# A change to a kernel

A Trainium2 kernel in raw Bass. Each change is traced through the code before it is run; then its result is given, and at the end why.

## The inputs

From the reference program:

~~~python
kernel_name = 'mk_macaron_d1_jaxref_r4_58a9b8'
_drawn_inputs = setup_inputs
def setup_inputs(seed: int=0):
    np.random.seed(seed)
    _w = jnp.asarray
    def _L0_attn_setup():
        import jax, jax.numpy as jnp
        import numpy as np
        B, S, D, H = (4, 2048, 256, 16)
        DH = D // H
        key = jax.random.key(seed)
        ks = jax.random.split(key, 11)
        sc = 0.02
        return {'x': jax.random.normal(ks[0], (B, S, D), dtype=jnp.float32), 'Wp': jax.random.normal(ks[1], (D, D), dtype=jnp.float32) * sc, 'bp': jnp.zeros((D,), dtype=jnp.float32), 'Wq': jax.random.normal(ks[2], (D, D), dtype=jnp.float32) * sc, 'bq': jnp.zeros((D,), dtype=jnp.float32), 'Wk': jax.random.normal(ks[3], (D, D), dtype=jnp.float32) * sc, 'bk': jnp.zeros((D,), dtype=jnp.float32), 'Wv': jax.random.normal(ks[4], (D, D), dtype=jnp.float32) * sc, 'bv': jnp.zeros((D,), dtype=jnp.float32), 'Wo': jax.random.normal(ks[5], (D, D), dtype=jnp.float32) * sc, 'bo': jnp.zeros((D,), dtype=jnp.float32)}
    _L0_attn_in = _L0_attn_setup()
    def _L0_ffn_setup():
        import jax, jax.numpy as jnp
        import numpy as np
        B, S, D = (4, 512, 256)
        O = 256
        E = 8
        K = 2
        key = jax.random.key(seed)
        k1, k2, k3, k4, k5 = jax.random.split(key, 5)
        scale = 1.0 / np.sqrt(D)
        x = jax.random.normal(k1, (B, S, D), dtype=jnp.float32)
        We = jax.random.uniform(k2, (E, D, O), dtype=jnp.float32, minval=-scale, maxval=scale)
        be = jax.random.uniform(k3, (E, O), dtype=jnp.float32, minval=-scale, maxval=scale)
        Wg = jax.random.uniform(k4, (D, E), dtype=jnp.float32, minval=-scale, maxval=scale)
        bg = jax.random.uniform(k5, (E,), dtype=jnp.float32, minval=-scale, maxval=scale)
        return {'x': x, 'We': We, 'be': be, 'Wg': Wg, 'bg': bg}
    _L0_ffn_in = _L0_ffn_setup()
    _d = {'L0_attn_x': _L0_attn_in['x'], 'L0_attn_Wp': _L0_attn_in['Wp'], 'L0_attn_bp': _L0_attn_in['bp'], 'L0_attn_Wq': _L0_attn_in['Wq'], 'L0_attn_bq': _L0_attn_in['bq'], 'L0_attn_Wk': _L0_attn_in['Wk'], 'L0_attn_bk': _L0_attn_in['bk'], 'L0_attn_Wv': _L0_attn_in['Wv'], 'L0_attn_bv': _L0_attn_in['bv'], 'L0_attn_Wo': _L0_attn_in['Wo'], 'L0_attn_bo': _L0_attn_in['bo'], 'L0_ffn_We': _L0_ffn_in['We'], 'L0_ffn_be': _L0_ffn_in['be'], 'L0_ffn_Wg': _L0_ffn_in['Wg'], 'L0_ffn_bg': _L0_ffn_in['bg']}
    _x0 = _d['L0_attn_x']
    _d['L0_attn_x'] = jax.random.normal(jax.random.fold_in(jax.random.key(seed), 1), (4, 2048, 256), dtype=_x0.dtype)
    del _x0
    return _d
def setup_inputs(seed=0):
    import zlib
    import numpy as np
    out = dict(_drawn_inputs(seed))
    spreads = {'L0_attn_bp': (0.0, 0.381),
     'L0_attn_bq': (0.0, 2.0),
     'L0_attn_bk': (0.0, 2.0),
     'L0_attn_bv': (0.0, 0.1),
     'L0_attn_bo': (0.0, 0.1)}
    factors = {'L0_attn_Wq': 22.068, 'L0_attn_Wk': 8.0}
    for name, (base, spread) in spreads.items():
        noise = np.random.default_rng([zlib.crc32(name.encode()), seed]).standard_normal(out[name].shape)
        drawn = base * np.exp(spread * noise) if base else spread * noise
        out[name] = jnp.asarray(drawn.astype(out[name].dtype))
    for name, factor in factors.items():
        out[name] = (out[name] * factor).astype(out[name].dtype)
    return out
~~~

## The kernel

This version passes the check below. Parts that the changes do not touch are left out, as marked.

~~~python
import concourse.bass as bass
from concourse import mybir
from contextlib import ExitStack
INPUTS = ["L0_attn_x", "L0_attn_Wp", "L0_attn_bp", "L0_attn_Wq", "L0_attn_bq", "L0_attn_Wk", "L0_attn_bk",
          "L0_attn_Wv", "L0_attn_bv", "L0_attn_Wo", "L0_attn_bo", "L0_ffn_We", "L0_ffn_be", "L0_ffn_Wg", "L0_ffn_bg"]
B, S, D, H, E = 4, 2048, 256, 16, 8
DH = D // H
PART = 128
TILES = B * S // PART
ROWS = S // TILES
KB = D // PART
PAIRS = TILES // 2
GROUPS = TILES // 2
BANK = 512
EPS = 1e-5
LOWEST_STEP, LAST_STEP = -1, GROUPS + 3
GATE_OPS = 14
RSTD_OPS = 4
ATTN_OPS = 16
MOVES = 2 * B
RESIDUAL_SUMS = 3
class Step:
    def __init__(self, const, reg=None):
        self.const, self.reg = const, reg
    def __add__(self, k):
        return Step(self.const + k, self.reg)
    def __sub__(self, k):
        return Step(self.const - k, self.reg)
    @property
    def slot(self):
        return self.const % 2
    def within(self, count):
        return self.reg is not None or 0 <= self.const < count
    def times(self, per, plus=0):
        value = per * self.const + plus
        return value if self.reg is None else self.reg * (2 * per) + value
def await_(eng, sem, value):
    if not isinstance(value, int) or value > 0:
        eng.wait_ge(sem, value)
def run_steps(eng, body):
    for s in range(LOWEST_STEP, LAST_STEP + 1):
        body(Step(s))
def build(nc, x, Wp, bp, Wq, bq, Wk, bk, Wv, bv, Wo, bo, We, be, Wg, bg, out):
    f32, f32r, u32 = mybir.dt.float32, mybir.dt.float32r, mybir.dt.uint32
    ACT, ALU, AX = mybir.ActivationFunctionType, mybir.AluOpType, mybir.AxisListType
    FFN1, FFN2 = 0, 1
    NF = 2
    LN1, LN2, LN3 = range(3)
    TA, TB, TO, TD = range(4)
    T_OF_LN = {LN1: TA, LN2: TB, LN3: TD}
    T_OF_FFN = {FFN1: TA, FFN2: TD}
    with ExitStack() as ctx:
        def sb(name, shape, dt=f32):
            return ctx.enter_context(nc.sbuf_tensor(name, shape, dt))
        def pb(name):
            return ctx.enter_context(nc.psum_tensor(name, [PART, BANK], f32))
        def sem(name):
            return ctx.enter_context(nc.semaphore(name))
# ... lines 59 to 123 left out
        mix_bank = [pb(f"mix_bank{b}") for b in range(2)]
        t_bank = {TO: tr_bank[0], TB: tr_bank[0], TA: tr_bank[1], TD: tr_bank[1]}
        flat_bank, logit_bank = tr_bank[1][0:NF * 2 * E, 0:2 * PART], tr_bank[1][:, 2 * PART:4 * PART]
        gateT_bank, proj_bank = tr_bank[0], tr_bank[1]
# ... lines 128 to 142 left out
        hi_done = [sem(f"hi_done{i}") for i in range(4)]
        lo_done = [sem(f"lo_done{i}") for i in range(4)]
        flat_done, flat_copied = sem("flat_done"), sem("flat_copied")
        logits_done, gate_ops, second_done = sem("logits_done"), sem("gate_ops"), sem("second_done")
        gateT_done, gateT_copied = sem("gateT_done"), sem("gateT_copied")
        bias_done = [sem(f"bias_done{f}") for f in range(NF)]
        bias_copied = [sem(f"bias_copied{f}") for f in range(NF)]
# ... lines 150 to 163 left out
        def gates_of(s):
            return slice(0 if (s + 1).within(PAIRS) else 2, 4 if (s - 4).within(GROUPS) else 2)
        def gate_round(f, n):
            return n if f == FFN1 else n + 5
        @block.sync
        def _(sp):
# ... lines 170 to 177 left out
            def body(s):
                if s.reg is None and s.const == 1:
                    for moved, source, done, value, arrived in (
                            (moved_qk[:], qk[:, 0:2], qk_copied, 2, qk_moved),
# ... lines 182 to 190 left out
                if a.within(GROUPS):
                    sp.wait_ge(sum_done[FFN2], a.times(2 * RESIDUAL_SUMS, 2 * RESIDUAL_SUMS))
                    if a.reg is None and a.const == GROUPS - 1:
                        sp.dma_start(out_tiles[:, TILES - 1, :], y[:, a.slot, 0, :]).then_inc(y_stored[a.slot], 16)
                        for b in range(B):
# ... lines 196 to 211 left out
        def _(pool):
# ... lines 213 to 233 left out
            for f in range(NF):
                pool.dma_start(bg_col[2 * E * f:2 * E * f + E, 0:1], bg.rearrange("(e o) -> e o", o=1)).then_inc(small_loaded, 16)
            def rstd_step(ln, n):
                done = rstd_done[ln]
                def after(k):
                    pool.wait_ge(done, n.times(RSTD_OPS, k))
                pool.wait_ge(stat_done[ln], n.times(4, 4))
                await_(pool, normed_done[ln], n.times(2))
                nc.gpsimd.tensor_tensor(var_eps[:, ln], mean_var[:, ln, :, 1], eps[:], ALU.add).then_inc(done, 1)
                nc.gpsimd.tensor_tensor(minus_mean[:, ln], mean_var[:, ln, :, 0], minus_one[:], ALU.mult).then_inc(done, 1)
                after(1)
                nc.gpsimd.tensor_tensor(rstd[:, ln], var_eps[:, ln], minus_half[:], ALU.pow).then_inc(done, 1)
                after(3)
                nc.gpsimd.tensor_tensor(shift[:, ln], minus_mean[:, ln], rstd[:, ln], ALU.mult).then_inc(done, 1)
            def base_step(f, n):
                if f == FFN1:
                    await_x(pool, n)
                else:
                    pool.wait_ge(x2_done, n.times(1, 1))
                pool.wait_ge(bias_copied[f], n.times(1, 1))
                await_(pool, sum_done[f], n.times(2 * RESIDUAL_SUMS))
                nc.gpsimd.tensor_tensor(base[:, f], (x_in if f == FFN1 else x2)[:, n.slot], bias_sum[:, f],
                                        ALU.add).then_inc(base_done[f], 1)
            def sum_step(f, n, t):
                done, first = sum_done[f], n.times(2 * RESIDUAL_SUMS, RESIDUAL_SUMS * t)
                pool.wait_ge(chain_done[f], n.times(8, 4 * t + 4))
                pool.wait_ge(scaled_done[f], n.times(4, 2 * t + 2))
                nc.gpsimd.tensor_tensor(chain_sum[:, f, t], chain_sum[:, f, t], scaled[:, f, t, 1], ALU.add).then_inc(done, 1)
                pool.wait_ge(done, n.times(2 * RESIDUAL_SUMS, RESIDUAL_SUMS * t + 1))
                pool.wait_ge(base_done[f], n.times(1, 1))
                nc.gpsimd.tensor_tensor(pool_sum[:, f, t], chain_sum[:, f, t, 0], base[:, f, t], ALU.add).then_inc(done, 1)
                pool.wait_ge(done, n.times(2 * RESIDUAL_SUMS, RESIDUAL_SUMS * t + 2))
                if f == FFN1:
                    await_(pool, normed_done[LN2], (n - 1).times(2))
                else:
                    await_(pool, y_stored[n.slot], n.times(8, -8 * n.slot))
                nc.gpsimd.tensor_tensor((x1 if f == FFN1 else y)[:, n.slot, t], pool_sum[:, f, t], chain_sum[:, f, t, 1],
                                        ALU.add).then_inc(done, 1)
            def x1_bo_step(n):
                if n.reg is None and n.const == 0:
                    pool.wait_ge(setup_dve, 7)
                await_(pool, x2_done, (n - 1).times(1))
                if n.reg is None and n.const in (2, PAIRS):
                    pool.wait_ge(x1_bo_moved, 16 * MOVES)
                if n.reg is None and n.const == PAIRS:
                    nc.gpsimd.tensor_copy(x1_bo[:, 0:2, :], moved_x1_bo[:]).then_inc(x1_bo_done, 1)
                    return
                pool.wait_ge(sum_done[FFN1], n.times(2 * RESIDUAL_SUMS, 2 * RESIDUAL_SUMS))
                nc.gpsimd.tensor_tensor(x1_bo[:, 2 * n.slot:2 * n.slot + 2, :], x1[:, n.slot],
                                        bo_all[:].unsqueeze(1).to_broadcast([PART, 2, D]), ALU.add).then_inc(x1_bo_done, 1)
            rstd_step(LN1, Step(0))
            def gather_step(n, s):
                if n.const == 2:
                    pool.wait_ge(rows_set, 1)
                await_(pool, base_done[FFN1], (s + 1).times(1, 1))
                for t in range(2):
                    j = 2 * n.const + t
                    nc.gpsimd.indirect_dma_start(
                        out=x_in[:, n.slot, t, :], out_offset=None, in_=x_rows[:, :],
                        in_offset=bass.IndirectOffsetOnAxis(ap=x_row[:, j:j + 1], axis=0)).then_inc(x_gathered[n.slot], 16)
            def fill_body(s):
                if s.const >= 0:
                    sum_step(FFN1, s, 0)
                rstd_step(LN1, s + 2)
                if s.const >= 0:
                    sum_step(FFN1, s, 1)
                    rstd_step(LN2, s)
                base_step(FFN1, s + 1)
                gather_step(s + 3, s)
                if s.const >= 1:
                    x1_bo_step(s - 1)
                if s.const == 3:
                    rstd_step(LN3, s - 3)
            def body(s):
                if s.const < 4:
                    fill_body(s)
                    return
                if s.within(PAIRS):
                    sum_step(FFN1, s, 0)
                    sum_step(FFN1, s, 1)
                    rstd_step(LN2, s)
                if (s - 4).within(GROUPS):
                    base_step(FFN2, s - 4)
                if (s - 3).within(GROUPS):
                    rstd_step(LN3, s - 3)
                if (s - 1).within(PAIRS + 1):
                    x1_bo_step(s - 1)
                if (s + 2).within(PAIRS):
                    rstd_step(LN1, s + 2)
                if (s + 1).within(PAIRS):
                    base_step(FFN1, s + 1)
                if (s - 4).within(GROUPS):
                    sum_step(FFN2, s - 4, 0)
                    sum_step(FFN2, s - 4, 1)
                if (s + 3).within(PAIRS):
                    gather_step(s + 3, s)
            run_steps(pool, body)
        @block.scalar
        def _(act):
# ... lines 333 to 337 left out
            nc.scalar.copy(wo_hi[:], tr_bank[0][:, :].rearrange("p (k n) -> p k n", k=KB)).then_inc(setup_act, 1)
            def hi_step(i, n):
                act.wait_ge(T_done[i], n.times(1, 1))
                if i in (TA, TD):
                    await_(act, bank_full[FFN1 if i == TA else FFN2], (n - 1).times(8))
                elif i == TB:
                    await_(act, v_done, n.times(1))
                else:
                    await_(act, proj_done, n.times(1))
                nc.scalar.copy(halves(i, n)[0][:].rearrange("p t k n -> p (t k n)"), t_bank[i][:, :]).then_inc(hi_done[i], 1)
# ... lines 348 to 351 left out
            def second_step(g, cs):
                act.wait_ge(gate_ops, g.times(GATE_OPS, 4))
                nc.scalar.activation(second[:, cs], margin[:, cs], ACT.Exp).then_inc(second_done, 1)
            def gateT_step(g):
                act.wait_ge(gateT_done, g.times(1, 1))
                await_(act, bias_done[FFN1], min(g.const, PAIRS) if g.reg is None else g.times(1))
                await_(act, bias_done[FFN2], (g - 5).times(1))
                nc.scalar.copy(gateT[:], gateT_bank[:, 0:PART]).then_inc(gateT_copied, 1)
            def normalise_step(ln, n):
                source = {LN1: x_in, LN2: x1, LN3: x2}[ln]
                act.wait_ge(rstd_done[ln], n.times(RSTD_OPS, RSTD_OPS))
                await_(act, T_done[T_OF_LN[ln]], n.times(1))
                for t in range(2):
                    nc.scalar.activation(normed[:, ln, t], source[:, n.slot, t], ACT.Identity,
                                         scale=rstd[:, ln, t:t + 1], bias=shift[:, ln, t:t + 1]).then_inc(normed_done[ln], 1)
            def bias_step(f, n):
                act.wait_ge(bias_done[f], n.times(1, 1))
                await_(act, base_done[f], n.times(1))
                nc.scalar.copy(bias_sum[:, f].rearrange("p t n -> p (t n)"), bias_bank[f][:, :]).then_inc(bias_copied[f], 1)
            def scale_step(f, n, t, parts=(0, 1)):
                act.wait_ge(gate_ops, gate_round(f, n).times(GATE_OPS, 12))
                for half in parts:
                    b = 2 * half
                    if half == 0:
                        await_(act, chain_done[f], (n - 1).times(8, 4 * t + 2))
                    else:
                        await_(act, sum_done[f], (n - 1).times(2 * RESIDUAL_SUMS, RESIDUAL_SUMS * t + 1))
                    act.wait_ge(bank_full[f], n.times(8, 4 * t + b + 1))
                    for j in range(2):
                        e = 2 * b + j
                        last = nc.scalar.activation(scaled[:, f, t, half, j], ffn_bank[b][:, j * D:(j + 1) * D],
                                                    ACT.Copy, scale=gate[:, 2 * f + t, e:e + 1])
                    last.then_inc(scaled_done[f], 1)
            def seed_step(n):
                if n.const == 0:
                    act.wait_ge(bias_set, 1)
                    act.wait_ge(setup_dve, 7)
                readers = [(bias_copied[FFN1], n.const + 2) if (n + 1).within(PAIRS) else (v_copied, n.const),
                           (bias_copied[FFN2], n.const - 3) if (n - 4).within(GROUPS) else (qk_copied, 2 * n.const)]
                for t, (read, value) in enumerate(readers):
                    await_(act, read, value)
                    nc.scalar.copy(mix_bank[t][:, :], bqkv[:, 0:2 * D]).then_inc(qk_seeded, 1)
            def qk_step(n, t):
                await_(act, attn_ops, (n - 2).times(ATTN_OPS, 3))
                if n.reg is None and n.const in (2, PAIRS):
                    act.wait_ge(qk_moved, 16 * MOVES)
                if n.reg is None and n.const == PAIRS:
                    nc.scalar.copy(qk[:, t], moved_qk[:, t]).then_inc(qk_copied, 1)
                    return
                act.wait_ge(qk_done, n.times(2, t + 1))
                nc.scalar.copy(qk[:, 2 * n.slot + t].rearrange("p w n -> p (w n)"), mix_bank[t][:, :]).then_inc(qk_copied, 1)
            def v_step(n):
                await_(act, attn_ops, (n - 2).times(ATTN_OPS, 14))
                if n.reg is None and n.const in (2, PAIRS):
                    act.wait_ge(v_moved, 16 * MOVES)
                if n.reg is None and n.const == PAIRS:
                    nc.scalar.copy(v[:, 0:2, :], moved_v[:]).then_inc(v_copied, 1)
                    return
                act.wait_ge(v_done, n.times(1, 1))
                nc.scalar.copy(v[:, 2 * n.slot:2 * n.slot + 2, :].rearrange("p t n -> p (t n)"),
                               mix_bank[0][:, :]).then_inc(v_copied, 1)
            def exp_step(a):
                act.wait_ge(attn_ops, a.times(ATTN_OPS, 7))
                await_(act, attn_ops, (a - 1).times(ATTN_OPS, 14))
                nc.scalar.activation(prob[:], score[:], ACT.Exp, scale=DH ** -0.5).then_inc(exp_done, 1)
            normalise_step(LN1, Step(0))
            for k in range(KB):
                act.wait_ge(we_loaded[k], 16)
# ... lines 420 to 426 left out
            for k in range(KB):
                nc.scalar.copy(wqkv_hi[:, k, 0:2 * D], ffn_bank[2 * k][:, :])
                nc.scalar.copy(wqkv_hi[:, k, 2 * D:3 * D], ffn_bank[2 * k + 1][:, 0:D]).then_inc(setup_act, 1)
            hi_step(TA, Step(0))
            act.wait_ge(setup_pe, 4)
            nc.scalar.copy(bv_wide[:], tr_bank[0][:, 0:KB * PART].rearrange("p (k n) -> p k n", k=KB)).then_inc(setup_act, 1)
            def body(s):
                ffn1, ffn2 = s.within(PAIRS), (s - 4).within(GROUPS)
                drains = s.reg is None and s.const >= PAIRS - 1
                if s.const < 4:
                    fill_body(s)
                    return
                if s.const == 4:
                    scale_step(FFN1, s, 0, (1,))
                    scale_step(FFN1, s, 1, (0,))
                    hi_step(TA, s + 1)
                    hi_step(TB, s - 1)
                    normalise_step(LN3, s - 4)
                    exp_step(s - 3)
                    scale_step(FFN1, s, 1, (1,))
                    qk_step(s - 1, 0)
                    qk_step(s - 1, 1)
                    hi_step(TD, s - 4)
                    v_step(s - 1)
                elif ffn1:
                    scale_step(FFN1, s, 0)
                    if (s + 1).within(PAIRS):
                        hi_step(TA, s + 1)
                    scale_step(FFN1, s, 1)
                flat_step(s + 1)
                if (s - 3).within(GROUPS):
                    hi_step(TO, s - 3)
                if (s - 1).within(PAIRS + 1) and s.const > 4:
                    qk_step(s - 1, 0)
# ... lines 461 to 465 left out
                if ffn2:
                    bias_step(FFN2, s - 4)
                if (s + 1).within(PAIRS):
                    bias_step(FFN1, s + 1)
                if s.within(PAIRS):
                    normalise_step(LN2, s)
                    seed_step(s)
                if ffn2:
                    scale_step(FFN2, s - 4, 0)
                if (s - 3).within(GROUPS):
                    normalise_step(LN3, s - 3)
                if (s - 3).within(GROUPS) and drains:
                    hi_step(TD, s - 3)
                if (s + 2).within(PAIRS):
                    normalise_step(LN1, s + 2)
                if (s - 2).within(GROUPS):
                    exp_step(s - 2)
                if ffn2:
                    scale_step(FFN2, s - 4, 1)
                if (s - 3).within(GROUPS) and not drains:
                    hi_step(TD, s - 3)
                if ffn1:
                    hi_step(TB, s)
            def fill_body(s):
                if s.const >= 0:
                    scale_step(FFN1, s, 0, (1,))
                    hi_step(TA, s + 1)
                if s.const >= 1:
                    hi_step(TB, s - 1)
                if s.const == 3:
                    exp_step(s - 3)
                if s.const >= 0:
                    scale_step(FFN1, s, 1)
                flat_step(s + 1)
                if s.const >= 1:
                    qk_step(s - 1, 0)
                second_step(s + 1, gates_of(s))
                normalise_step(LN1, s + 2)
                if s.const >= 1:
                    qk_step(s - 1, 1)
                    v_step(s - 1)
                scale_step(FFN1, s + 1, 0, (0,))
                if s.const == 3:
                    hi_step(TO, s - 3)
                gateT_step(s + 1)
                if s.const >= 0:
                    normalise_step(LN2, s)
                bias_step(FFN1, s + 1)
                if s.const >= 0:
                    seed_step(s)
            run_steps(act, body)
        @block.vector
        def _(dve):
            def stats_step(ln, n):
                source = {LN1: x_in, LN2: x1, LN3: x2}[ln]
                if ln == LN1:
                    await_x(dve, n)
                for t in range(2):
                    if ln == LN2:
                        dve.wait_ge(sum_done[FFN1], n.times(2 * RESIDUAL_SUMS, RESIDUAL_SUMS * (t + 1)))
                    elif ln == LN3 and t == 0:
                        dve.wait_ge(x2_done, n.times(1, 1))
                    if t == 0:
                        await_(dve, rstd_done[ln], n.times(RSTD_OPS))
                    nc.vector.bn_stats(stats[:, ln, t], source[:, n.slot, t]).then_inc(stat_done[ln], 1)
                dve.wait_ge(stat_done[ln], n.times(4, 2))
                for t in range(2):
                    nc.vector.bn_aggr(mean_var[:, ln, t], stats[:, ln, t]).then_inc(stat_done[ln], 1)
            def lo_step(i, n):
                dve.wait_ge(hi_done[i], n.times(1, 1))
                hi, lo = halves(i, n)
                nc.vector.tensor_tensor(lo[:].rearrange("p t k n -> p (t k n)"), t_bank[i][:, :],
                                        hi[:].rearrange("p t k n -> p (t k n)").bitcast(f32),
                                        ALU.subtract).then_inc(lo_done[i], 1)
            def gate_step(g, cs, part):
                ops, nf = gate_ops, cs.stop - cs.start
# ... lines 542 to 576 left out
                else:
                    after(11)
                    await_(dve, scaled_done[FFN1], min(4 * g.const, 4 * PAIRS) if g.reg is None else g.times(4))
                    await_(dve, scaled_done[FFN2], (g - 5).times(4))
                    nc.vector.tensor_tensor(gate[:, cs], hot_share[:, cs, 0], hot_share[:, cs, 1], ALU.add).then_inc(ops, 1)
                    after(12)
# ... lines 583 to 586 left out
                    nc.vector.tensor_tensor(gate_parts[:, cs, 1:4:2, :], gate[:, cs].unsqueeze(2).to_broadcast([PART, nf, 2, E]),
                                            gate_parts[:, cs, 0:4:2, :], ALU.subtract).then_inc(ops, 1)
            def chain_step(f, n, t, b):
                done = chain_done[f]
                if b == 1:
                    dve.wait_ge(gate_ops, gate_round(f, n).times(GATE_OPS, 12))
                    dve.wait_ge(scaled_done[f], n.times(4, 2 * t + 1))
                    await_(dve, sum_done[f], (n - 1).times(2 * RESIDUAL_SUMS, RESIDUAL_SUMS * (t + 1)))
                dve.wait_ge(bank_full[f], n.times(8, 4 * t + b + 1))
                for j in range(2):
                    e = 2 * b + j
                    if b == 1:
                        start = scaled[:, f, t, 0, j]
                    else:
                        start = chain_sum[:, f, t, j]
                        dve.wait_ge(done, n.times(8, 4 * t + 1 + j))
                    nc.vector.scalar_tensor_tensor(out=chain_sum[:, f, t, j], in0=ffn_bank[b][:, j * D:(j + 1) * D],
                                                   scalar=gate[:, 2 * f + t, e:e + 1], in1=start,
                                                   op0=ALU.mult, op1=ALU.add).then_inc(done, 1)
# ... lines 606 to 608 left out
            def slots_of(a, first):
                return [(2 * a.slot + first + i) % 4 for i in range(2)]
            def score_step(a):
                ops = attn_ops
                dve.wait_ge(qk_copied, a.times(2, 4))
                q_slots = slots_of(a, 1)
                for m in range(3):
                    k_slots = slots_of(a, m)
                    both = len(runs(q_slots)) == 1 and len(runs(k_slots)) == 1
                    if both:
                        last = nc.vector.tensor_tensor(prod[:, m], qk[:, q_slots[0]:q_slots[0] + 2, 0],
                                                       qk[:, k_slots[0]:k_slots[0] + 2, 1], ALU.mult)
                    else:
                        for t in range(2):
                            last = nc.vector.tensor_tensor(prod[:, m, t], qk[:, q_slots[t], 0], qk[:, k_slots[t], 1], ALU.mult)
                    last.then_inc(ops, 1)
            def score_sum_step(a):
                ops = attn_ops
                dve.wait_ge(ops, a.times(ATTN_OPS, 3))
                nc.vector.tensor_reduce(score[:].rearrange("p m h -> p (m h)"),
                                        prod[:].rearrange("p m t (h d) -> p (m t h) d", d=DH), AX.X, ALU.add).then_inc(ops, 1)
            def weights_step(a, part):
                ops = attn_ops
                def after(k):
                    dve.wait_ge(ops, a.times(ATTN_OPS, k))
                if part == 0:
                    after(4)
                    nc.vector.tensor_reduce(most[:], score[:].rearrange("p m h -> p h m"), AX.X, ALU.max).then_inc(ops, 2)
                    after(6)
                    nc.vector.tensor_tensor(score[:], score[:], most[:].unsqueeze(1).to_broadcast([PART, 3, 2 * H]),
                                            ALU.subtract).then_inc(ops, 1)
                else:
                    dve.wait_ge(exp_done, a.times(1, 1))
                    nc.vector.tensor_reduce(total[:, 0], prob[:].rearrange("p m h -> p h m"), AX.X, ALU.add).then_inc(ops, 2)
                    after(9)
                    nc.vector.reciprocal(total[:, 1], total[:, 0]).then_inc(ops, 1)
                    after(10)
                    nc.vector.tensor_tensor(prob[:], prob[:], total[:, 1].unsqueeze(1).to_broadcast([PART, 3, 2 * H]),
                                            ALU.mult).then_inc(ops, 1)
            def value_step(a):
                ops = attn_ops
                dve.wait_ge(ops, a.times(ATTN_OPS, 11))
                dve.wait_ge(v_copied, a.times(1, 2))
                for m in range(3):
                    for t0, t1, at in runs(slots_of(a, m)):
                        nt = t1 - t0
                        last = nc.vector.tensor_tensor(
                            prod[:, m, t0:t1].rearrange("p t (h d) -> p (t h) d", d=DH),
                            v[:, at].rearrange("p t (h d) -> p (t h) d", d=DH),
                            prob[:, m, t0 * H:t1 * H].unsqueeze(2).to_broadcast([PART, nt * H, DH]), ALU.mult)
                    last.then_inc(ops, 1)
            def value_sum_step(a):
                ops = attn_ops
                dve.wait_ge(ops, a.times(ATTN_OPS, 13))
                nc.vector.tensor_tensor(prod[:, 0], prod[:, 0], prod[:, 1], ALU.add).then_inc(ops, 1)
                dve.wait_ge(ops, a.times(ATTN_OPS, 15))
                await_(dve, T_done[TO], a.times(1))
                nc.vector.tensor_tensor(attn[:], prod[:, 0], prod[:, 2], ALU.add).then_inc(ops, 1)
            def x2_step(a):
                dve.wait_ge(proj_done, a.times(1, 1))
                dve.wait_ge(x1_bo_done, a.times(1, 2))
                await_(dve, base_done[FFN2], (a - 1).times(1))
                for t0, t1, at in runs(slots_of(a, 1)):
                    last = nc.vector.tensor_tensor(x2[:, a.slot, t0:t1].rearrange("p t n -> p (t n)"),
                                                   proj_bank[:, t0 * D:t1 * D],
                                                   x1_bo[:, at].rearrange("p t n -> p (t n)"), ALU.add)
                last.then_inc(x2_done, 1)
# ... lines 676 to 679 left out
            dve.wait_ge(consts_set, 1)
            stats_step(LN1, Step(0))
            dve.wait_ge(bp_loaded, 16 * KB)
            nc.vector.tensor_copy(bp_wide[:], bp_col[:].unsqueeze(2).to_broadcast([PART, KB, PART])).then_inc(setup_dve, 1)
# ... lines 684 to 711 left out
            for t in range(NF * 2):
                nc.vector.tensor_scalar(out=be_raw[:], in0=be_lo[:], scalar1=row_mask[:, 2 * t + 1:2 * t + 2],
                                        scalar2=None, op0=ALU.mult).then_inc(masks_set, 1)
                dve.wait_ge(masks_set, 2 * t + 1)
                nc.vector.scalar_tensor_tensor(out=be_rows[:, t, :], in0=be_hi[:], scalar=row_mask[:, 2 * t:2 * t + 1],
# ... lines 717 to 719 left out
            def body(s):
                ffn1, ffn2 = s.within(PAIRS), (s - 4).within(GROUPS)
                drains = s.reg is None and s.const >= PAIRS - 1
                drained = s.reg is None and s.const >= PAIRS
                if s.const < 4:
                    fill_body(s)
                    return
                if s.const == 4:
                    chain_step(FFN1, s, 0, 3)
                    chain_step(FFN1, s, 1, 1)
                    lo_step(TA, s + 1)
                    lo_step(TB, s - 1)
                    weights_step(s - 3, 1)
                    value_step(s - 3)
                    chain_step(FFN1, s, 1, 3)
                    lo_step(TD, s - 4)
                    value_sum_step(s - 3)
                elif ffn1:
                    weights_step(s - 3, 1)
                    chain_step(FFN1, s, 0, 1)
                    value_step(s - 3)
                    chain_step(FFN1, s, 0, 3)
                    if (s + 1).within(PAIRS):
                        lo_step(TA, s + 1)
                    value_sum_step(s - 3)
                    chain_step(FFN1, s, 1, 1)
                    chain_step(FFN1, s, 1, 3)
                gate_step(s + 1, gates_of(s), 0)
                if (s - 3).within(GROUPS):
                    lo_step(TO, s - 3)
                gate_step(s + 1, gates_of(s), 1)
                gate_step(s + 1, gates_of(s), 2)
                if s.within(PAIRS):
                    stats_step(LN2, s)
                if (s - 3).within(GROUPS):
                    x2_step(s - 3)
                    stats_step(LN3, s - 3)
                if (s + 2).within(PAIRS):
                    stats_step(LN1, s + 2)
                if (s - 2).within(GROUPS):
                    score_step(s - 2)
                if ffn2:
                    chain_step(FFN2, s - 4, 0, 1)
                if (s - 2).within(GROUPS):
                    score_sum_step(s - 2)
                if ffn2:
                    chain_step(FFN2, s - 4, 0, 3)
                if (s - 2).within(GROUPS):
                    weights_step(s - 2, 0)
                if (s - 3).within(GROUPS) and drains:
                    lo_step(TD, s - 3)
                if ffn2:
                    chain_step(FFN2, s - 4, 1, 1)
                if (s - 2).within(GROUPS) and drains:
                    weights_step(s - 2, 1)
                    value_step(s - 2)
                    value_sum_step(s - 2)
                if ffn2:
                    chain_step(FFN2, s - 4, 1, 3)
                if (s - 3).within(GROUPS) and not drains:
                    lo_step(TD, s - 3)
                if ffn1:
                    lo_step(TB, s)
            def fill_body(s):
                if s.const >= 0:
                    chain_step(FFN1, s, 0, 3)
                    lo_step(TA, s + 1)
                if s.const >= 1:
                    lo_step(TB, s - 1)
                if s.const == 3:
                    weights_step(s - 3, 1)
                if s.const >= 0:
                    chain_step(FFN1, s, 1, 1)
                stats_step(LN1, s + 2)
                if s.const == 3:
                    value_step(s - 3)
                if s.const >= 0:
                    chain_step(FFN1, s, 1, 3)
                gate_step(s + 1, gates_of(s), 0)
                if s.const == 3:
                    value_sum_step(s - 3)
                gate_step(s + 1, gates_of(s), 1)
                gate_step(s + 1, gates_of(s), 2)
                if s.const == 3:
                    lo_step(TO, s - 3)
                if s.const >= 0:
                    stats_step(LN2, s)
                chain_step(FFN1, s + 1, 0, 1)
                if s.const == 3:
                    x2_step(s - 3)
                    stats_step(LN3, s - 3)
                if s.const >= 2:
                    score_step(s - 2)
                    score_sum_step(s - 2)
                    weights_step(s - 2, 0)
            run_steps(dve, body)
        @block.tensor
        def _(pe):
            pe.wait_ge(ident_set, 2)
            pe.wait_ge(w_loaded, 16 * 4)
            for w in range(3):
                for ob in range(KB):
                    for mb in range(KB):
                        bank = ffn_bank[2 * mb + (w == 2)]
                        at = (w % 2) * D + ob * PART
                        nc.tensor.transpose(bank[:, at:at + PART], w_raw[:, w, ob, mb * PART:(mb + 1) * PART], ident[:])
            for ob in range(KB):
                for mb in range(KB):
# ... lines 828 to 838 left out
            def product(dest, i, n, t, w_hi_, w_lo_, c0, c1, first=True):
                hi, lo = halves(i, n)
                for k in range(KB):
                    nc.tensor.matmul(dest, hi[:, t, k, :], w_hi_[:, k, c0:c1], start=(first and k == 0), stop=False, skip_group_check=not first)
                    nc.tensor.matmul(dest, hi[:, t, k, :], w_lo_[:, k, c0:c1], start=False, stop=False, skip_group_check=not first)
                    last = nc.tensor.matmul(dest, lo[:, t, k, :], w_hi_[:, k, c0:c1], start=False, stop=(k == KB - 1), skip_group_check=not first)
                return last
            def after_pair(n, per=1):
                return per * PAIRS if n.reg is None and n.const >= PAIRS else n.times(per, per)
            def after_group(a, per=1):
                return per * GROUPS if a.reg is None and a.const >= GROUPS else a.times(per, per)
            def T_step(i, n, s):
                source = attn if i == TO else normed[:, {TA: LN1, TB: LN2, TD: LN3}[i]]
                if i == TO:
                    pe.wait_ge(attn_ops, n.times(ATTN_OPS, ATTN_OPS))
                    await_(pe, lo_done[TB], after_pair(s - 1))
                else:
                    pe.wait_ge(normed_done[{TA: LN1, TB: LN2, TD: LN3}[i]], n.times(2, 2))
                    if i == TA and s.const == 4:
                        pe.wait_ge(x2_done, 1)
                    elif i == TA:
                        await_(pe, lo_done[TD], (s - 4).times(1, 1))
                    elif i == TB:
                        pe.wait_ge(gateT_copied, (s + 1).times(1, 1))
                    else:
                        pe.wait_ge(x2_done, (s - 3).times(1, 1))
                for t in range(2):
                    for k in range(KB):
                        at = (t * KB + k) * PART
                        last = nc.tensor.transpose(t_bank[i][:, at:at + PART], source[:, t, k * PART:(k + 1) * PART], ident[:])
                last.then_inc(T_done[i], 1)
            def logits_step(s):
                cs = gates_of(s)
                layers = range(cs.start // 2, cs.stop // 2)
                for f in layers:
                    i = T_OF_FFN[f]
                    n = s + 1 if i == TA else s - 4
                    pe.wait_ge(lo_done[i], n.times(1, 1))
                    for j, (T, k) in enumerate((T, k) for T in halves(i, n) for k in range(KB)):
                        last = nc.tensor.matmul(flat_bank, wg[:, f, k].rearrange("p g w e -> p (g w e)").bitcast(f32r), T[:, :, k, :],
                                                start=(f == layers[0] and j == 0), stop=(f == layers[-1] and j == 3))
                last.then_inc(flat_done, 1)
            def logitsT_step(s):
                pe.wait_ge(flat_copied, (s + 1).times(1, 1))
                for t in range(2):
                    last = nc.tensor.transpose(logit_bank[:, t * NF * 2 * E:(t + 1) * NF * 2 * E],
                                               flat_logits[:, t * PART:(t + 1) * PART], ident[0:NF * 2 * E, 0:NF * 2 * E])
                last.then_inc(logits_done, 1)
            def gateT_step(s):
                pe.wait_ge(gate_ops, (s + 1).times(GATE_OPS, GATE_OPS))
                await_(pe, lo_done[TO], after_group(s - 3))
                if s.reg is None:
                    await_(pe, lo_done[TB], after_pair(s - 1))
                nc.tensor.transpose(gateT_bank[:, 0:PART], gate_parts[:].rearrange("p c k e -> p (c k e)"),
                                    ident[:]).then_inc(gateT_done, 1)
            def bias_step(f, s):
                if s.reg is None and s.const == -1:
                    pe.wait_ge(setup_dve, 7)
                    pe.wait_ge(masks_set, 2 * NF * 2)
                pe.wait_ge(gateT_copied, (s + 1).times(1, 1))
                if f == FFN1:
                    await_(pe, v_copied, (s - 1).times(1, 1))
                else:
                    await_(pe, qk_copied, after_pair(s - 1, 2))
                if s.reg is None:
                    await_(pe, bias_copied[f], (s + 1 if f == FFN1 else s - 4).times(1))
                for t in range(2):
                    last = nc.tensor.matmul(bias_bank[f][:, t * D:(t + 1) * D], gateT[:], be_rows[:, 2 * f + t, :],
                                            start=(t == 0), stop=True, skip_group_check=(t == 1))
                last.then_inc(bias_done[f], 1)
            def ffn_step(f, n, s, t, banks=range(4)):
                i = T_OF_FFN[f]
                pe.wait_ge(lo_done[i], n.times(1, 1))
                for b in banks:
                    if t == 1:
                        before = (f, n, 0)
                    elif f == FFN1:
                        before = (FFN2, s - 5, 1) if (s - 5).within(GROUPS) else (FFN1, n - 1, 1)
                    else:
                        before = (FFN1, s, 1) if s.within(PAIRS) else (FFN2, n - 1, 1)
                    g, m, u = before
                    if b % 2:
                        await_(pe, chain_done[g], m.times(8, 4 * u + b + 1))
                    else:
                        await_(pe, scaled_done[g], m.times(4, 2 * u + b // 2 + 1))
                    product(ffn_bank[b][:, :], i, n, t, we_hi, we_lo, b * BANK, (b + 1) * BANK).then_inc(bank_full[f], 1)
            def qk_step(n, s, t):
                if t == 0:
                    pe.wait_ge(lo_done[TB], n.times(1, 1))
                pe.wait_ge(qk_seeded, n.times(2, t + 1))
                product(mix_bank[t][:, :], TB, n, t, wqkv_hi, wqkv_lo, 0, 2 * D, first=False).then_inc(qk_done, 1)
            def v_step(n):
                pe.wait_ge(qk_copied, n.times(2, 1))
                for t in range(2):
                    last = product(v_bank[:, t * D:(t + 1) * D], TB, n, t, wqkv_hi, wqkv_lo, 2 * D, 3 * D, first=(t == 0))
                last.then_inc(v_done, 1)
            def projection_step(a, s):
                pe.wait_ge(lo_done[TO], a.times(1, 1))
                pe.wait_ge(gate_ops, (s + 1).times(GATE_OPS, 2))
                for t in range(2):
                    last = product(proj_bank[:, t * D:(t + 1) * D], TO, a, t, wo_hi, wo_lo, 0, D)
                last.then_inc(proj_done, 1)
            T_step(TA, Step(0), Step(-1))
            pe.wait_ge(setup_dve, 2)
            for bank, c0, c1 in ((mix_bank[0], 0, 2 * D), (mix_bank[1], D, 3 * D)):
# ... lines 944 to 950 left out
                                           bqkv[:, 2 * D + mb * PART:2 * D + (mb + 1) * PART], ident[:])
            last.then_inc(setup_pe, 1)
            pe.wait_ge(setup_act, 9)
            for mb in range(KB):
                last = nc.tensor.matmul(mix_bank[0][:, 0:D], bv_wide[:, mb, :], woT[:, mb, :],
                                        start=(mb == 0), stop=(mb == KB - 1))
            last.then_inc(setup_pe, 1)
            def body(s):
                drains = s.reg is None and s.const >= PAIRS - 1
                drained = s.reg is None and s.const >= PAIRS
                if s.const < 4:
                    fill_body(s)
                    return
                if s.const == 4:
                    ffn_step(FFN1, s, s, 0, range(3, 4))
                    ffn_step(FFN1, s, s, 1, range(0, 2))
                    T_step(TA, s + 1, s)
                    T_step(TB, s - 1, s - 1)
                    ffn_step(FFN1, s, s, 1, range(2, 4))
                    qk_step(s - 1, s, 0)
                    qk_step(s - 1, s, 1)
                    pe.wait_ge(lo_done[TA], s.const + 2)
                    T_step(TD, s - 4, s - 1)
                    v_step(s - 1)
                    pe.wait_ge(lo_done[TD], 1)
                elif s.within(PAIRS):
                    ffn_step(FFN1, s, s, 0)
                    if (s + 1).within(PAIRS):
                        T_step(TA, s + 1, s)
                    ffn_step(FFN1, s, s, 1)
                logits_step(s)
                if drained:
                    ffn_step(FFN2, s - 4, s, 0, range(0, 1))
                    logitsT_step(s)
                    ffn_step(FFN2, s - 4, s, 0, range(1, 2))
                if (s - 1).within(PAIRS) and s.const > 4:
                    qk_step(s - 1, s, 0)
                if s.const == 4:
                    ffn_step(FFN2, s - 4, s, 0, range(0, 1))
                if not drained:
                    logitsT_step(s)
                if (s - 3).within(GROUPS):
                    T_step(TO, s - 3, s)
                if (s - 1).within(PAIRS) and s.const > 4:
                    qk_step(s - 1, s, 1)
                    v_step(s - 1)
                if drained:
                    ffn_step(FFN2, s - 4, s, 0, range(2, 3))
                if (s - 3).within(GROUPS):
                    projection_step(s - 3, s)
                gateT_step(s)
                if (s - 4).within(GROUPS):
                    if not drained and s.const > 4:
                        ffn_step(FFN2, s - 4, s, 0, range(0, 1))
                    bias_step(FFN2, s)
                    if drained:
                        ffn_step(FFN2, s - 4, s, 0, range(3, 4))
                if (s + 1).within(PAIRS):
                    bias_step(FFN1, s)
                if (s - 4).within(GROUPS):
                    if not drained:
                        ffn_step(FFN2, s - 4, s, 0, range(1, 4))
                    ffn_step(FFN2, s - 4, s, 1, range(0, 2 if drained else 1 if drains else 4))
                if (s - 3).within(GROUPS):
                    T_step(TD, s - 3, s)
                if (s - 4).within(GROUPS) and drains:
                    ffn_step(FFN2, s - 4, s, 1, range(2 if drained else 1, 4))
                if s.within(PAIRS):
                    T_step(TB, s, s)
            def fill_body(s):
                if s.const >= 1:
                    ffn_step(FFN1, s, s, 0, range(3, 4))
                if s.const >= 0:
                    ffn_step(FFN1, s, s, 1, range(0, 1))
                    T_step(TA, s + 1, s)
                if s.const >= 1:
                    T_step(TB, s - 1, s - 1)
                if s.const >= 0:
                    ffn_step(FFN1, s, s, 1, range(1, 4))
                logits_step(s)
                if s.const >= 1:
                    qk_step(s - 1, s, 0)
                    logitsT_step(s)
                    qk_step(s - 1, s, 1)
                    v_step(s - 1)
                if s.const == -1:
                    logitsT_step(s)
                ffn_step(FFN1, s + 1, s + 1, 0, range(0, 1))
                if s.const == 0:
                    logitsT_step(s)
                if s.const == 3:
                    T_step(TO, s - 3, s)
                ffn_step(FFN1, s + 1, s + 1, 0, range(1, 2))
                if s.const >= 1:
                    gateT_step(s)
                ffn_step(FFN1, s + 1, s + 1, 0, range(2, 3))
                if s.const < 1:
                    gateT_step(s)
                if s.const == -1:
                    ffn_step(FFN1, s + 1, s + 1, 0, range(3, 4))
                if s.const == 3:
                    projection_step(s - 3, s)
                bias_step(FFN1, s)
            run_steps(pe, body)
def kernel(**inputs):
    import numpy as np
    import concourse.bacc as bacc
    from concourse.bass_utils import run_bass_kernel_spmd
    nc = bacc.Bacc("TRN2", target_bir_lowering=False, num_devices=1)
    arrays, args = {}, []
    for name in INPUTS:
        a = np.ascontiguousarray(inputs[name])
        arrays[f"in_{name}"] = a
        args.append(nc.dram_tensor(f"in_{name}", a.shape, mybir.dt.from_np(a.dtype), kind="ExternalInput").ap())
    out = nc.dram_tensor("out_x", (B, S, D), mybir.dt.float32, kind="ExternalOutput").ap()
    build(nc, *args, out)
    return run_bass_kernel_spmd(nc, [arrays], core_ids=[0]).results[0]["out_x"]
~~~

## The check

Each version is built for the chip and then run in the instruction-level simulator with its race detector on. The run must end, and the outputs must be finite and agree with the reference within bounds. A version can fail by a data race, a semaphore race, a deadlock, NaN or inf, wrong values, a read of memory that it has not written, or a refusal by the build. The simulator fills memory that was never written with NaN and refuses most reads of bytes that still belong to an earlier tile.

## Change 1, to the kernel above

~~~diff
--- before.py
+++ after.py
@@ -294,10 +294,9 @@
             def fill_body(s):
                 if s.const >= 0:
                     sum_step(FFN1, s, 0)
-                rstd_step(LN1, s + 2)
-                if s.const >= 0:
                     sum_step(FFN1, s, 1)
                     rstd_step(LN2, s)
+                rstd_step(LN1, s + 2)
                 base_step(FFN1, s + 1)
                 gather_step(s + 3, s)
                 if s.const >= 1:
@@ -441,6 +440,7 @@
                     scale_step(FFN1, s, 1, (0,))
                     hi_step(TA, s + 1)
                     hi_step(TB, s - 1)
+                    seed_step(s - 1)
                     normalise_step(LN3, s - 4)
                     exp_step(s - 3)
                     scale_step(FFN1, s, 1, (1,))
@@ -492,6 +492,7 @@
                     hi_step(TA, s + 1)
                 if s.const >= 1:
                     hi_step(TB, s - 1)
+                    seed_step(s - 1)
                 if s.const == 3:
                     exp_step(s - 3)
                 if s.const >= 0:
@@ -500,19 +501,17 @@
                 if s.const >= 1:
                     qk_step(s - 1, 0)
                 second_step(s + 1, gates_of(s))
-                normalise_step(LN1, s + 2)
                 if s.const >= 1:
                     qk_step(s - 1, 1)
                     v_step(s - 1)
                 scale_step(FFN1, s + 1, 0, (0,))
-                if s.const == 3:
-                    hi_step(TO, s - 3)
                 gateT_step(s + 1)
                 if s.const >= 0:
                     normalise_step(LN2, s)
                 bias_step(FFN1, s + 1)
-                if s.const >= 0:
-                    seed_step(s)
+                if s.const == 3:
+                    hi_step(TO, s - 3)
+                normalise_step(LN1, s + 2)
             run_steps(act, body)
         @block.vector
         def _(dve):
@@ -790,7 +789,6 @@
                     weights_step(s - 3, 1)
                 if s.const >= 0:
                     chain_step(FFN1, s, 1, 1)
-                stats_step(LN1, s + 2)
                 if s.const == 3:
                     value_step(s - 3)
                 if s.const >= 0:
@@ -800,16 +798,18 @@
                     value_sum_step(s - 3)
                 gate_step(s + 1, gates_of(s), 1)
                 gate_step(s + 1, gates_of(s), 2)
+                if s.const >= 0:
+                    stats_step(LN2, s)
+                stats_step(LN1, s + 2)
+                chain_step(FFN1, s + 1, 0, 1)
                 if s.const == 3:
                     lo_step(TO, s - 3)
-                if s.const >= 0:
-                    stats_step(LN2, s)
-                chain_step(FFN1, s + 1, 0, 1)
+                if s.const >= 2:
+                    score_step(s - 2)
                 if s.const == 3:
                     x2_step(s - 3)
                     stats_step(LN3, s - 3)
                 if s.const >= 2:
-                    score_step(s - 2)
                     score_sum_step(s - 2)
                     weights_step(s - 2, 0)
             run_steps(dve, body)
@@ -963,6 +963,7 @@
                     return
                 if s.const == 4:
                     ffn_step(FFN1, s, s, 0, range(3, 4))
+                    projection_step(s - 4, s - 1)
                     ffn_step(FFN1, s, s, 1, range(0, 2))
                     T_step(TA, s + 1, s)
                     T_step(TB, s - 1, s - 1)
@@ -994,6 +995,8 @@
                 if (s - 1).within(PAIRS) and s.const > 4:
                     qk_step(s - 1, s, 1)
                     v_step(s - 1)
+                if s.const == 4:
+                    ffn_step(FFN2, s - 4, s, 0, range(1, 2))
                 if drained:
                     ffn_step(FFN2, s - 4, s, 0, range(2, 3))
                 if (s - 3).within(GROUPS):
@@ -1009,7 +1012,7 @@
                     bias_step(FFN1, s)
                 if (s - 4).within(GROUPS):
                     if not drained:
-                        ffn_step(FFN2, s - 4, s, 0, range(1, 4))
+                        ffn_step(FFN2, s - 4, s, 0, range(1 if s.const > 4 else 2, 4))
                     ffn_step(FFN2, s - 4, s, 1, range(0, 2 if drained else 1 if drains else 4))
                 if (s - 3).within(GROUPS):
                     T_step(TD, s - 3, s)
@@ -1038,8 +1041,6 @@
                 ffn_step(FFN1, s + 1, s + 1, 0, range(0, 1))
                 if s.const == 0:
                     logitsT_step(s)
-                if s.const == 3:
-                    T_step(TO, s - 3, s)
                 ffn_step(FFN1, s + 1, s + 1, 0, range(1, 2))
                 if s.const >= 1:
                     gateT_step(s)
@@ -1049,7 +1050,7 @@
                 if s.const == -1:
                     ffn_step(FFN1, s + 1, s + 1, 0, range(3, 4))
                 if s.const == 3:
-                    projection_step(s - 3, s)
+                    T_step(TO, s - 3, s)
                 bias_step(FFN1, s)
             run_steps(pe, body)
 def kernel(**inputs):
~~~

### Trace

1. The hunks of change 1, in the diff's order.
- Pool `fill_body`: `rstd_step(LN1, s + 2)` moves behind `sum_step(FFN1, s, 1)` and `rstd_step(LN2, s)`. Touches `var_eps`, `minus_mean`, `rstd`, `shift`, `rstd_done`.
- ACT, step 4 of `body`: adds `seed_step(s - 1)` after `hi_step(TB, s - 1)`. Touches `mix_bank[0..1]`, `qk_seeded`.
- ACT `fill_body`: `seed_step` goes from the end of step s to step s+1 as `seed_step(s - 1)`.
- ACT `fill_body` tail: `normalise_step(LN1, s + 2)` and `hi_step(TO, s - 3)` move to the end, behind `gateT_step` and `bias_step`. Touches `normed`, `tr_bank[0]`, `hi_done[TO]`.
- DVE `fill_body`: `stats_step(LN1, s + 2)` moves behind the gate steps; `lo_step(TO)` moves behind `stats_step(LN2)` and `chain_step(FFN1, s + 1, 0, 1)`; `score_step(s - 2)` moves ahead of `x2_step`. Touches `prod`, `attn_ops`, `lo_done[TO]`.
- PE step 4: adds `projection_step(s - 4, s - 1)`, and splits FFN2 bank 1 off range(1, 4). Touches `tr_bank[1]`, `proj_done`, `ffn_bank[1]`.
- PE `fill_body`: at s=3, `T_step(TO, 0, 3)` moves from before `gateT_step(3)` to after it, and `projection_step(0, 3)` leaves this step. Touches `tr_bank[0]`, `T_done[TO]`, `proj_done`.

2. Pool and the LN1 chain. Does pool now wait for LN1 statistics that cannot arrive? At s=0 pool needs `stat_done[LN2] >= 4` and then `stat_done[LN1] >= 12`. DVE issues `stats_step(LN2, 0)` and then `stats_step(LN1, 2)` in the same order. The LN2 statistics need `sum_done[FFN1]` 3 and 6, which pool raises before `rstd_step(LN2, 0)`. The orders agree. At s=-1 only LN1 pair 1 is processed.

3. Does the later `normalise_step(LN1, s + 2)` starve PE? `T_step(TA, s + 1, s)` needs `normed_done[LN1] >= 2(s+1)+2`. For s=0 that is pair 1, normalised at the end of ACT's step -1. For s=4 it is pair 5, normalised at the end of step 3. Each comes a step ahead on ACT, so no cycle is formed by this move.

4. Does the later normalise meet the gather of `x_in`? `gather_step(s + 3, s)` overwrites slot (s+1)%2 after `base_done[FFN1] >= s+2`. That base needs `bias_copied[FFN1] >= s+2`, raised by ACT's `bias_step(FFN1, s + 1)` in step s. `normalise_step(LN1, s + 1)` was issued at the end of step s-1, earlier in ACT's FIFO. The statistics of pair s+1 were awaited by pool in `rstd_step(LN1, s + 1)` of step s-1. Both readers precede the gather.

5. Do the moved seeds write a bank that is still in use? For s=1, n=0: `bias_copied[FFN1] >= 2` was raised in ACT's steps -1 and 0, and the second reader has value `2*0`, so there is no wait. For s=2, n=1: `bias_copied[FFN1] >= 3` and `qk_copied >= 2`, both raised by step 1. PE does not touch `mix_bank` again before `pe.wait_ge(qk_seeded, n.times(2, t + 1))`, or before the next `bias_step(FFN1, s)`, which awaits `v_copied` at s. For s=4, n=3: values 5 and 6, both already raised. `seed_step(4)` follows later in the same body. The sequence 0, 1, 2, 3, 4 is kept, so `qk_seeded` counts as before.

6. `score_step` moved up at s=3: does `score_step(1)` overwrite `prod` while `value_sum_step(0)` still reads it? DVE runs `lo_step(TO, 0)` first, which waits on `hi_done[TO]`, hence `T_done[TO]`, hence `attn_ops >= 16`. That count includes the last read of `prod`. The order holds, provided the TO chain runs at all, and that leads to PE's order.

7. PE at s=3, new order: `ffn_step(FFN1, 4, 4, 0, range(0, 1))`, `range(1, 2)`, then `gateT_step(3)` (because `s.const >= 1`), `range(2, 3)`, then `T_step(TO, 0, 3)`, then `bias_step(FFN1, 3)`. What does `gateT_step(3)` wait for? Its lines are `pe.wait_ge(gate_ops, (s + 1).times(GATE_OPS, GATE_OPS))`, `await_(pe, lo_done[TO], after_group(s - 3))` and the TB wait. `after_group(Step(0))`: const 0 is below GROUPS (32), so the value is `a.times(1, 1)` = 1*0 + 1 = 1. `await_` emits a wait for any value above 0. PE therefore waits for `lo_done[TO] >= 1`.
For s=1 and s=2 the values are -1 and 0, so nothing was emitted there.

8. Who raises `lo_done[TO]` to 1? Among the printed lines only `lo_step(TO, 0)` does, on DVE at s=3. Its first line is `dve.wait_ge(hi_done[i], n.times(1, 1))`, that is `hi_done[TO] >= 1`. `hi_step(TO, 0)` on ACT raises that, and it opens with `act.wait_ge(T_done[i], n.times(1, 1))`, that is `T_done[TO] >= 1`. `T_done[TO]` is raised by `last.then_inc(T_done[i], 1)` in `T_step(TO, 0, 3)`. That instruction now stands behind `gateT_step(3)` in PE's own stream, and PE cannot pass the wait.

9. Could another increment break the circle? `hi_done` and `lo_done` come from four semaphores each, indexed by TA, TB, TO, TD = 0, 1, 2, 3. `lo_step(TB)` and `lo_step(TA)` raise indices 1 and 0. An extra increment of index 2 in the left-out setup lines would make `gateT_step` stop protecting `tr_bank[0]` in the version before; no printed line has one. Before the change `T_step(TO, 0, 3)` stood ahead of `gateT_step(3)`, so the value 1 was reachable.

10. ACT closes a second loop of its own. Its step 3 now has `gateT_step(4)` before `hi_step(TO, 0)`. `act.wait_ge(gateT_done, g.times(1, 1))` asks for 5, raised by PE's blocked `gateT_step(3)`. So even with `T_done[TO]` raised, `lo_done[TO]` would need `hi_step(TO, 0)`, which is behind that wait on ACT, while PE's gate transpose waits for `lo_done[TO]`. The new ordering reverses the use of `tr_bank[0]` (gates first, then TO), but the wait still encodes the old one. The left-out part of `flat_step` does not bear on these waits.

11. PE step 4, briefly. `projection_step(0, 3)` waits for `lo_done[TO] >= 1` and `gate_ops >= 58`, then DVE's `x2_step(0)` follows it, and `T_step(TA, 5, 4)` has `x2_done >= 1`. The FFN2 split covers bank 0, bank 1, then 2 and 3, so `bank_full[FFN2]` keeps its order. This code is never reached.

12. Weighing. Steps -1 to 2 show no unordered access in the traced moves. At s=3 PE stops on `lo_done[TO] >= 1`, ACT on `gateT_done >= 5`, and DVE on `hi_done[TO] >= 1`, on every schedule, since these waits lie in fixed engine streams. The forecast is a deadlock in the last fill step.

Verdict before the run: it deadlocks (chance of passing: 3 in 100).

### Result

The version deadlocked.

~~~text
DeadlockException: Deadlock detected!
simulate(): machine quiescent with 12 timeline(s) still parked — deadlock:
  Core 0: ACT waits for PE, PE waits for DVE, DVE waits for ACT.
  Core 0: ACT is stuck at I-2904 (EventSemaphore, just before kernel.py:358): gateT_done (Sem150) is 4 and must be >= 5. PE I-10793 (Matmult, kernel.py:892) would add 1, but comes 1 instruction after I-10792, where PE is stuck; 32 more instructions would add to it.
  Core 0: PE is stuck at I-10792 (EventSemaphore, just before kernel.py:892): lo_done2 (Sem143) is 0 and must be >= 1. DVE I-6034 (TensorTensor, kernel.py:536) would add 1, but DVE is stuck at it; 31 more instructions would add to it.
  Core 0: DVE is stuck at I-6034 (TensorTensor, kernel.py:536): hi_done2 (Sem139) is 0 and must be >= 1. ACT I-2914 (TensorCopy, kernel.py:346) would add 1, but comes 7 instructions after I-2904, where ACT is stuck; 
~~~

## Trying a fix

Steps 7, 8 and 10 found it: PE's `lo_done2` 0 of 1 is `gateT_step(3)`, DVE's `hi_done2` 0 of 1 is `lo_step(TO, 0)`, ACT's `gateT_done` 4 of 5 is `gateT_step(4)`. The waits must follow the new order: drop TO's there, and make `T_step(TO, 0, 3)` await `gateT_copied >= 5`.

~~~diff
--- before.py
+++ after.py
@@ -852,4 +852,6 @@
                 if i == TO:
                     pe.wait_ge(attn_ops, n.times(ATTN_OPS, ATTN_OPS))
+                    if s.const == 3:
+                        pe.wait_ge(gateT_copied, (s + 1).times(1, 1))
                     await_(pe, lo_done[TB], after_pair(s - 1))
                 else:
@@ -887,5 +889,6 @@
             def gateT_step(s):
                 pe.wait_ge(gate_ops, (s + 1).times(GATE_OPS, GATE_OPS))
-                await_(pe, lo_done[TO], after_group(s - 3))
+                if s.const > 3:
+                    await_(pe, lo_done[TO], after_group(s - 3))
                 if s.reg is None:
                     await_(pe, lo_done[TB], after_pair(s - 1))
~~~

At step 3 the gate transpose needs only `lo_done[TB] >= 3`; ACT's copy makes `gateT_copied` 5, which releases TO. `projection_step(0, 3)` awaits `lo_done[TO]` before `T_step(TB, 3, 3)` reuses `tr_bank[0]`. From step 4 TO again precedes the gates, so the old wait stays reachable. The projection and split FFN2 bank have not run yet; a hidden race or stall there, or in left-out lines, is the remaining risk, though the printed counts agree. Chance of passing: 86 in 100.

The patched version passed the check.

The run confirms both edits together; neither was tested alone, and the patched version was not run on a chip. The patch cures the fault and keeps every move of the change. It gives up only the overlap of TO's transposes with ACT's gate copy, which the shared bank forbids. One phrase is false: "needs only `lo_done[TB] >= 3`"; `gateT_step(3)` also waits for `gate_ops` >= 4*14 + 14 = 70.

## Why change 1 failed

The rule comes from the code and the message: a wait must not need work queued behind it on its own engine, directly or through others. Formerly TO used `tr_bank[0]` first on PE and ACT, so the value was reachable.

A chip would hang too: the Trainium skill's page on debugging hangs names unsatisfiable semaphore waits as a cause (not run).

The trace in hindsight. Steps 7, 8 and 10 decided it, and they hold.

The result settles the doubt of step 9: both TO counts were 0 at the stop, so no left-out line had raised them. The trace named two loops through one stale wait, and the patched version has neither. The deadlocked run could not show that the order beyond the stop was free of races; the patched version's pass reports none there, the moved projection and the split FFN2 bank of step 11 included.

To carry over. When a change swaps the order in which two users take a shared buffer, here a PSUM bank, check every wait that guards the handover: one that needs the other user's later work must go for that round, and the opposite order must be held by a wait, a new one unless an existing one already does it. Evaluate each wait's value at the swapped step, and see that no increment it needs is queued behind it, directly or through the waits of other engines.
